# A change to a kernel

A Trainium2 kernel in raw Bass. Each change is traced through the code before it is run; then its result is given, and at the end why.

## The kernel

This version passes the check below. Parts that the changes do not touch are left out, as marked.

~~~python
from contextlib import ExitStack
import concourse.bass as bass
from concourse import mybir
F32 = mybir.dt.float32
F32R = mybir.dt.float32r
F16 = mybir.dt.float16
BF16 = mybir.dt.bfloat16
ALU = mybir.AluOpType
ACT = mybir.ActivationFunctionType
AX_X = mybir.AxisListType.X
P = 128
EPS = 1e-6
QUANT_EPS = 1e-5
ROUND = 12582912.0
def build(nc, x, cond, w, out):
    B, S, D = x.shape
    C = cond.shape[1]
    F = w["gate_w"].shape[0]
    H = 16
    DH = D // H
    SCALE = (H / D) ** 0.5
    KD = D // P
    KF = F // P
    TT = S // P
# ... lines 25 to 30 left out
    NCH = 2 * KF
    HALF = S // 2
    STEPS = 2 * H
# ... lines 34 to 36 left out
    GROUP = 4
# ... lines 38 to 41 left out
    T_OP = (T_OT + 3, T_OT + 4)
    T_SQ2, T_XN2, T_XT2, T_H2, T_HH2, T_HL2 = [T_OT + n for n in (6, 7, 8, 9, 10, 10)]
# ... lines 44 to 50 stand in the diff
    NG = H // GROUP
    KINDS = ("attn_gamma_w", "attn_beta_w", "ffn_gamma_w", "ffn_beta_w", "norm_w", "attn_alpha_w", "ffn_alpha_w")
    NSC = 5
    with ExitStack() as ctx:
        def sb(name, shape, dt=F32):
            return ctx.enter_context(nc.sbuf_tensor(name, shape, dt))
# ... lines 57 to 64 left out
        x2_d = nc.dram_tensor("x2_d", (B, S, D), F32).ap()
        wqkv = [sb(f"wqkv{i}", [P, KD, 3 * D], F32R) for i in range(2)]
# ... lines 67 to 73 stand in the diff
        half_pow = sb("half_pow", [P, TT], F32)
        condr = sb("condr", [B, C])
        condT = sb("condT", [C, B])
        p32 = sb("p32", [P, NP_BUF, 2 * S])
# ... lines 78 to 82 left out
        cur = sb("cur", [P, 2, NSC * KD])
        wabs = sb("wabs", [P, 1])
        wmean = sb("wmean", [P, 1])
        winv = sb("winv", [P, 1])
        wdeq = sb("wdeq", [P, 1])
        xa = sb("xa", [P, TT, D])
        xr = sb("xr", [P, TT, D])
        x1 = sb("x1", [P, TT, D])
        al = sb("al", [P, 3 * D])
        arow = al[0:B, :]
        obrow = xr[0:B, 0, :]
# ... lines 94 to 103 stand in the diff
        negmax = sb("negmax", [P, H, TT])
# ... lines 105 to 110 left out
        th = sb("th", [P, 2, HALF])
        ug = sb("ug", [P, 2, HALF])
        xt = [t[:, :, :].rearrange("p n t -> p (n t)") for t in (th, ug)]
        xn_flat = xn[:, :, :].rearrange("p t d -> p (t d)")
# ... lines 115 to 148 stand in the diff
        xa_load xr_load al_load sq1 ms1 rs1 xn1 xt1 h32_1 hh1 hl1
        qk_mm qk_h qk_r qk_m qk_l v_mm v_h parts0_st parts1_st v_st stack0_ld stack1_ld v0_ld v1_ld
# ... lines 151 to 159 left out
        def need(eng, name, per, b, k):
            v = b * per + k
            if isinstance(v, int) and (v <= 0 or b >= B):
                return
            eng.wait_ge(s[name], v)
# ... lines 165 to 169 left out
        def run_pipeline(eng, iteration):
            for i in range(-1, B + 1):
                iteration(i, i >= 1, 0 <= i < B, i + 1 < B)
        def timeline(i, prev, here, prep):
            there = (prep, here, prev)
            def at(z, t):
                return [i + 1 - t // STEPS] if t % STEPS == z and there[t // STEPS] else []
            def stream(z, t0):
                third = next(n for n in range(3) if t0 <= z + n * STEPS < t0 + STEPS)
                return [(i + 1 - third, z + third * STEPS - t0)] if there[third] else []
# ... lines 180 to 190 stand in the diff
                     [t[:, :, :].rearrange("p k n -> p (k n)")[:, 512 * g:512 * g + 512] for t in dst])
                    for g in range(len(tiles) // 4)]
        def cols(raw):
            return lambda r, k: raw[:, r, k * P:(k + 1) * P]
        WG = (groups(cols(raw_qkvo), 3 * KD, KD, wqkv)
# ... lines 196 to 202 stand in the diff
        @block.sync
        def _(sp):
            def need_sp(name, per, b, k):
                need(sp, name, per, b, k)
                past(sp, b)
            sp.dma_start(condr[:, :], cond).then_inc(s["cond_load"], 16)
# ... lines 209 to 222 left out
                need_sp("st_mm", 2 * STEPS, b - 1, HT * 4 * (tile + 1))
# ... lines 224 to 229 left out
                need_sp("pv_mm", NG * KT, b - 1, NG * KT // 2 * (tile + 1))
# ... lines 231 to 241 left out
            def store_parts(b, j):
                need_sp("qk_l", 2 * KD, b, j + 1)
                sp.dma_start(parts_d[bass.ds(b, 1), j % 2, :, (j // 2) * P:(j // 2 + 1) * P, :].rearrange("o n p t -> p (o n) t"),
                             qk3[:, j % 2, :, :]).then_inc(s[f"parts{j % 2}_st"], 16)
            def store_x2(b):
                need_sp("x2_", 2, b, 2)
# ... lines 248 to 257 stand in the diff
                    sp.dma_start(xa[:, :, :], rows_of(x, nxt)).then_inc(s["xa_load"], 16)
                if not isinstance(i, int) or i >= 2:
                    store_x2(i - 2)
                if prev:
                    need_sp("x1_", 2, last, 0)
                    sp.dma_start(xr[:, :, :], rows_of(x, last)).then_inc(s["xr_load"], 16)
# ... lines 264 to 274 left out
                if prep:
# ... lines 276 to 282 left out
                    sp.dma_start(v_d[bass.ds(nxt, 1), :, :, :, :].rearrange("o p t h w -> p (o t h w)"), v3[:, :, :, :]).then_inc(s["v_st"], 16)
                    v_load(nxt, 0)
                if here:
                    shift(i, 3)
# ... lines 287 to 311 stand in the diff
        def _(pool):
            pool.memset(ident[:, :], 0.0).then_inc(s["ident_set"], 1)
            pool.memset(ident_bf[:, :], 0.0).then_inc(s["ident_set"], 1)
# ... lines 315 to 340 left out
            def a_low(b, n):
                need(pool, "ah", NCH, b, n + 1)
                need(pool, "y_mm", NCH, b, n - 1)
                pool.tensor_tensor(a2[1][:, n % 2, :], a32[:, n % 2, :], a2[0][:, n % 2, :].bitcast(F32), ALU.subtract).then_inc(s["a_lo"], 1)
            def iteration(i, *there):
                at, stream = timeline(i, *there)
                for z in range(STEPS):
                    for b in at(z, T_SQ1):
                        rstd(b, 1)
                    for b in at(z, T_SQ2):
# ... lines 351 to 357 stand in the diff
                        h_lo(b, 2, hs)
# ... lines 359 to 361 left out
                    if isinstance(i, int) and i == -1 and z == T_V[1] + 3:
                        pool.wait_ge(s["wt_lo"], len(WG))
                        pool.wait_ge(s["qk_l"], 2 * KD)
                        pool.memset(kst[KROWS:KROWS + NPART, :, :], 1.0).then_inc(s["kones"], 1)
# ... lines 366 to 397 stand in the diff
                for g, (_, dst) in enumerate(gs):
                    act.wait_ge(s[t_sem], g + 1)
                    act.copy(dst[0], wbank[g % 4][:, :]).then_inc(s[hi_sem], 1)
# ... lines 401 to 414 left out
            def o_out(b, g):
                need(act, "pv_mm", NG * KT, b, KT * (g + 1))
                need(act, "o_tr", NG, b, g)
                act.copy(oraw[:, :], pvb[:, :]).then_inc(s["o_raw"], 1)
            def tanh(b, n):
                need(act, "gh_mm", NCH, b, n + 1)
# ... lines 421 to 427 stand in the diff
                act.copy(a2[0][:, n % 2, :], a32[:, n % 2, :]).then_inc(s["ah"], 1)
            def qk_high(b, j):
                need(act, "qk_mm", 2 * KD, b, j + 1)
                need(act, f"parts{j % 2}_st", 16 * KD, b, 16 * (j // 2))
                act.copy(qk3[:, j % 2, 0, :], gen[QK_BANK[j]][:, :]).then_inc(s["qk_h"], 1)
            def v_high(b, j):
                need(act, "v_mm", TT // 2, b, j + 1)
                need(act, "v_st", 16, b, 0)
                act.copy(v3[:, 2 * j:2 * j + 2, :, 0:DH], gen[V_BANK[j]][:, :].rearrange("p (t h d) -> p t h d", t=2, h=H)).then_inc(s["v_h"], 1)
            def qk_middle(b, j):
                need(act, "qk_r", 2 * KD, b, j + 1)
                act.copy(qk3[:, j % 2, 1, :], rest[j]).then_inc(s["qk_m"], 1)
            def o_high(b):
# ... lines 441 to 447 stand in the diff
                    for b, m in stream(z, T_PV + 1):
# ... lines 449 to 453 left out
                    for j, t in enumerate(T_V):
                        for b in at(z, t + 1):
# ... lines 456 to 462 stand in the diff
                        for b in at(z, t + 2):
# ... lines 464 to 478 left out
                    for b in at(z, T_HH2):
# ... lines 480 to 506 stand in the diff
            dve.tensor_copy(condT[:, :], gen[0][0:C, 0:B]).then_inc(s["cond_tc"], 1)
            dve.wait_ge(s["cw_t"], 1)
            n_cwT = len(KINDS) * D
            dve.tensor_copy(p32_flat[0:C, n_cw:n_cw + n_cwT], core_flat[0:C, 0:n_cwT]).then_inc(s["cw_tc"], 1)
# ... lines 511 to 519 left out
            def split_lo(gs, hi_sem, lo_sem):
                for g, (_, dst) in enumerate(gs):
                    dve.wait_ge(s[hi_sem], g + 1)
                    dve.tensor_tensor(dst[1], wbank[g % 4][:, :], dst[0].bitcast(F32), ALU.subtract).then_inc(s[lo_sem], 1)
# ... lines 524 to 529 left out
            def affine(b, i, gamma, beta, c):
                for k in range(KD):
                    need(dve, f"xt{i}", KD, b, k + 1)
                    scale = cur[:, c, gamma * KD + k:gamma * KD + k + 1]
# ... lines 534 to 540 left out
            def scaled(name, to, src, col):
                dve.tensor_tensor(tiles(to), tiles(src[:, :]),
                                  al[:, col:col + D].unsqueeze(1).broadcast_to([P, 2, D]), ALU.mult).then_inc(s[name], 1)
# ... lines 544 to 557 left out
            def heads_out(b, g):
# ... lines 559 to 565 left out
                dve.tensor_tensor(o[:, :, g * GROUP * DH:(g + 1) * GROUP * DH].rearrange("p q (h d) -> p q h d", d=DH), pv[:, :, :, 0:DH],
                                  orec[:, :, :].unsqueeze(3).broadcast_to([P, TT, GROUP, DH]), ALU.mult).then_inc(s["o_norm"], 1)
            def qk_rest(b, j):
                need(dve, "qk_h", 2 * KD, b, j + 1)
                dve.tensor_tensor(rest[j], gen[QK_BANK[j]][:, :], qk3[:, j % 2, 0, :], ALU.subtract).then_inc(s["qk_r"], 1)
# ... lines 571 to 577 stand in the diff
                    need(dve, "xr_load", 16, b, 16)
# ... lines 579 to 595 stand in the diff
                need(dve, "y_mm", NCH, b, KF * (c + 1))
# ... lines 597 to 617 stand in the diff
                    for c in range(2):
                        for b in at(z, T_DOWN[KF * (c + 1) - 1] + 1):
                            second_residual(b, c)
                    for b, m in stream(z, T_PV + 2):
                        if m % (2 * KT) == 2 * KT - 1:
                            heads_out(b, m // (2 * KT))
# ... lines 624 to 636 stand in the diff
                        dve.tensor_copy(cur[:, 0, :].unsqueeze(2), table[:, :, bass.ds(b, 1)]).then_inc(s["cur_set"], 1)
# ... lines 638 to 652 left out
                        o_low(b)
# ... lines 654 to 678 stand in the diff
                dve.tensor_reduce(q[0], hb[t % 2], AX_X, ALU.max, apply_absolute_value=True).then_inc(s["amax"], 1)
                need(dve, "amax", TT, b, t + 1)
                dve.tensor_scalar(q[1], q[0], QUANT_EPS, 1.0 / 127.0, ALU.max, ALU.mult).then_inc(s["qscale"], 1)
                need(dve, "qscale", 3 * TT, b, 3 * t + 1)
                dve.reciprocal(q[2], q[1]).then_inc(s["qscale"], 1)
                dve.tensor_scalar(q[3], q[1], wmean[:, 0:1], None, ALU.mult).then_inc(s["qscale"], 1)
                need(dve, "qscale", 3 * TT, b, 3 * t + 3)
                need(dve, "qi_", TT, b, t - 1)
                dve.tensor_scalar(q32[t % 2], hb[t % 2], q[2], ROUND, ALU.mult, ALU.add).then_inc(s["q32_"], 1)
            def q_copy(b, t):
                need(dve, "q_t", TT, b, t + 1)
                need(dve, "d_mm", TT, b, t - 1)
                dve.tensor_scalar(qT[t % 2], qt_bank, 127.0, -128.0, ALU.min, ALU.max).then_inc(s["q_tc"], 1)
            def finish(b, t):
# ... lines 693 to 718 stand in the diff
                passes = [(l[a], r[c]) for l, r in terms for a, c in ((0, 0), (0, 1), (1, 0))]
                for i, (l, r) in enumerate(passes):
                    last = pe.matmul(out_, l, r, start=start and i == 0, stop=stop and i == len(passes) - 1, **kw)
                return last
# ... lines 723 to 739 left out
            def transpose_weights(gs, t_sem, lo_sem):
                for g, (src, _) in enumerate(gs):
                    if gs is WG and g == 4 * KD * KD // 4:
                        pe.wait_ge(s["raw_ffn_load"], 16 * 3)
                    if g >= 4:
                        pe.wait_ge(s[lo_sem], g - 3)
                    for i, a in enumerate(src):
                        last = pe.transpose(wbank[g % 4][:, i * P:(i + 1) * P], a, ident[:, :])
                    last.then_inc(s[t_sem], 1)
# ... lines 749 to 758 left out
            def col(pair, k, a, n):
                return [t[:, k, a:a + n] for t in pair]
# ... lines 761 to 770 left out
            def scores(b, m):
                g, kt, pair = m // (2 * KT), m % (2 * KT) // 2, m % 2
# ... lines 773 to 810 left out
            def turn_o(b):
                need(pe, "o_norm", NG, b, NG)
                need(pe, "a_", NCH, b, 0)
# ... lines 814 to 820 stand in the diff
                    need(pe, "ol", KD, b, KD)
                if c == 1:
# ... lines 823 to 829 stand in the diff
                c, j = n // KF, n % KF
# ... lines 831 to 839 stand in the diff
                c, j = n // KF, n % KF
# ... lines 841 to 846 left out
                for t in range(2):
                    last = exact(gen[Y_BANK][:, t * D:(t + 1) * D],
# ... lines 849 to 868 stand in the diff
                    if not turned:
# ... lines 870 to 909 left out
                            swiglu_down(b, n)
# ... lines 911 to 935 stand in the diff
                    last = pe.transpose(qt_bank[:, j * P:(j + 1) * P], qi[t % 2][:, j * P:(j + 1) * P], ident_bf[:, :])
                last.then_inc(s["q_t"], 1)
            def down(b, t):
                need(pe, "q_tc", TT, b, t + 1)
                need(pe, "final", TT, b, t)
# ... lines 941 to 960 stand in the diff
_INS = ["x", "cond_256"] + ["L0_cond_" + n for n in _L0] + ["L1_cond_" + n for n in _L1]
# ... lines 962 to 976 left out
~~~

## The check

Each version is built for the chip and then run in the instruction-level simulator with its race detector on. The run must end, and the outputs must be finite and agree with the reference within bounds. A version can fail by a data race, a semaphore race, a deadlock, NaN or inf, wrong values, a read of memory that it has not written, or a refusal by the build. The simulator fills memory that was never written with NaN and refuses most reads of bytes that still belong to an earlier tile.

## Change 1, to the kernel above

~~~diff
--- before.py
+++ after.py
@@ -44,7 +44,10 @@
     T_GH = [T_OT + 13 + n - (n > 5) for n in range(NCH)]
     T_DOWN = [t + 2 for t in T_GH]
     T_BIAS = T_OT + 17
-    Z_TERN = 4
+    Z_TERN = 10
+    Z_UP = 29
+    Z_TILES = 30
+    T_SLOTS = 2
     assert T_DOWN[-1] + 1 < 3 * STEPS
     KT = S // P
     NP_BUF = 6
@@ -67,7 +70,7 @@
         wo = [sb(f"wo{i}", [P, KD, D], F32R) for i in range(2)]
         wgh = [sb(f"wgh{i}", [P, KD, 2 * F], F32R) for i in range(2)]
         wout = [sb(f"wout{i}", [P, KF, D], F32R) for i in range(2)]
-        wup = wgh
+        wdown = sb("wdown", [P, KF, D], BF16)
         ident = sb("ident", [P, P], F32)
         ident_bf = sb("ident_bf", [P, P], BF16)
         ones = sb("ones", [P, P], F32)
@@ -94,10 +97,12 @@
         xn = sb("xn", [P, TT, D])
         stat = sb("stat", [P, 2, 3, TT])
         h32 = sb("h32", [P, KD, S])
+        hp_at = nc.sbuf_base
         hp = [sb(f"hp{i}", [P, KD, S], F32R) for i in range(2)]
         hs = [sb(f"hs{i}", [P, KD, S], F32R) for i in range(2)]
         qk3 = sb("qk3", [P, 2, NPART, S], BF16)
         v3 = sb("v3", [P, TT, H, VW])
+        stack_at = nc.sbuf_base
         qst = sb("qst", [P, H, S], BF16)
         kst = sb("kst", [P, H, S], BF16)
         vst = sb("vst", [P, TT, H, VW])
@@ -115,34 +120,46 @@
         rest = xt + [xn_flat[:, 0:S], xn_flat[:, S:2 * S]]
         a32 = sb("a32", [P, 2, HALF])
         a2 = [sb(f"a2{i}", [P, 2, HALF], F32R) for i in range(2)]
-        wdown = vst[:, :, :, :].rearrange("p t h w -> p (t h w)").bitcast(BF16)[:, 0:KF * D].rearrange("p (k n) -> p k n", n=D)
-        ge = p32
-        hb = [qst[:, 4 * i:4 * i + 4, :].bitcast(F32).rearrange("p a b -> p (a b)") for i in range(2)]
-        q32 = [qst[:, 8 + 4 * i:12 + 4 * i, :].bitcast(F32).rearrange("p a b -> p (a b)") for i in range(2)]
-        qi = [kst[:, 2 * i:2 * i + 2, :].rearrange("p a b -> p (a b)") for i in range(2)]
-        qT = [kst[:, 4 + 2 * i:6 + 2 * i, :].rearrange("p a b -> p (a b)") for i in range(2)]
+        wup = [nc.alloc_sbuf_tensor_at(f"wup{n}", [P, KD, 2 * F], F32R, offset=stack_at + n * H * S * 2) for n in range(2)]
+        raw_hp = nc.alloc_sbuf_tensor_at("raw_hp", [P, 2 * KD * S], F32, offset=hp_at)
+        v3_flat = v3[:, :, :, :].rearrange("p t h w -> p (t h w)")
+        vst_all = vst[:, :, :, :].rearrange("p t h w -> p (t h w)")
+        raw_up = [v3_flat.rearrange("p (n i) -> p n i", i=D), raw_hp[:, :].rearrange("p (n i) -> p n i", i=D)]
+        raw_down = v3_flat[:, 0:KD * F]
+        tern = raw_hp[:, 0:KD * F // 2].bitcast(BF16)
+        tiles_p32 = [p32[:, n, :] for n in range(NP_BUF)]
+        ge = tiles_p32[0].rearrange("p (c t) -> p c t", c=2)
+        hb, q32 = tiles_p32[1:3], tiles_p32[3:5]
+        xn_b = tiles_p32[5].rearrange("p (t d) -> p t d", d=D)
+        xr_b = vst_all[:, 0:TT * D].rearrange("p (t d) -> p t d", d=D)
+        x1_b = vst_all[:, TT * D:2 * TT * D].rearrange("p (t d) -> p t d", d=D)
+        h32_b = qk3[:, :, :, :].rearrange("p a n t -> p (a n t)")[:, 0:2 * KD * S].bitcast(F32).rearrange("p (k t) -> p k t", k=KD)
+        qi = [v3_flat.bitcast(BF16)[:, F * n:F * (n + 1)] for n in range(2)]
+        qT = [v3_flat.bitcast(BF16)[:, F * (2 + n):F * (3 + n)] for n in range(2)]
         qs = sb("qs", [P, TT, 4])
         stage_q = qst[:, :, :].rearrange("p h t -> p (h t)").bitcast(F32)
         stage_k = kst[:, :, :].rearrange("p h t -> p (h t)").bitcast(F32)
         raw_qkvo = stage_q[:, 0:4 * KD * D].rearrange("p (n i) -> p n i", i=D)
         raw_out = stage_q[:, 4 * KD * D:4 * KD * D + KD * F].rearrange("p (n i) -> p n i", i=F)
         raw_gh = stage_k.rearrange("p (n i) -> p n i", i=D)
-        raw_up = stage_q.rearrange("p (n i) -> p n i", i=D)
-        raw_down = stage_k[:, 0:KD * F]
-        tern_t = stage_k[:, KD * F:2 * KD * F]
-        tern = tern_t.bitcast(BF16)[:, 0:KD * F]
         core = ps("core", [P, 4, 512])
         smb = [core[:, n, :] for n in range(2)]
         stb = [core[:, 2 + n, :] for n in range(2)]
         core_flat = core[:, :, :].rearrange("p a b -> p (a b)")
         pvb = ps("pvb", [P, 512])
         gen = [ps(f"gen{i}", [P, 512]) for i in range(3)]
-        xt_bank = gen[0][:, 0:KD * P]
-        down_bank = gen[1][:, 0:D]
+        xt_bank = gen[1][:, 0:KD * P]
+        down_bank = gen[1][:, D:2 * D]
         qt_bank = pvb[:, :].bitcast(BF16)
         XT_BANK, QK_BANK, V_BANK, OT_BANK, OP_BANK = (2, 0), (0, 1, 1, 2), (0, 2), (0, 1), (1, 2)
         Y_BANK = 2
         wbank = gen + [pvb]
+        up_bank = smb + stb
+        tern_bank = gen[1][:, :].bitcast(BF16)
+        def two_banks(b, pair):
+            return (0, 2) if b == B - 1 else pair
+        def gh_bank(b, n):
+            return gen[0] if b == B - 1 else gen[n % 2]
         names = """past raw_ffn_load raw_up_load raw_down_load raw_qkvo_load cond_load ob_load ident_set consts_set cond_t cond_tc cw_t cw_tc
         tab_mm tab_copy row_mm row_copy row_ob alpha_stored kones
         wt_t wt_hi wt_lo cur_set cur2_set
@@ -180,11 +197,21 @@
             return at, stream
         L_SQ3, L_XN3, L_XT3, L_H3, L_HH3 = -3, -2, -2, -1, -1
         L_Q, L_QT, L_DOWN = 0, 1, 2
-        def tiles_at(i, prev, here, nxt):
-            def at(z, lag):
-                n = (z - lag) // TT
-                return [(i + n, (z - lag) % TT)] if (here, nxt, prev)[n] else []
+        FIRST_TILE = L_SQ3
+        N_BETWEEN = STEPS - Z_TILES + STEPS
+        def tile_at(step):
+            def at(lag):
+                n = step - lag
+                return [(n // TT, n % TT)] if 0 <= n < B * TT else []
             return at
+        def run_between(i, z, first_half, second_half):
+            n = z - Z_TILES if i == B - 1 else z + STEPS - Z_TILES if i == B else -1
+            if n >= 0:
+                (first_half, second_half)[n % T_SLOTS](tile_at(FIRST_TILE + n // T_SLOTS))
+        def run_after(first_half, second_half):
+            for step in range(FIRST_TILE + N_BETWEEN // T_SLOTS, B * TT + L_DOWN):
+                first_half(tile_at(step))
+                second_half(tile_at(step))
         def groups(raw, rows, kchunks, dst):
             tiles = [(r, k) for k in range(kchunks) for r in range(rows)]
             return [([raw(r, k) for r, k in tiles[4 * g:4 * g + 4]],
@@ -196,7 +223,7 @@
               + groups(cols(raw_qkvo[:, 3 * KD:4 * KD, :]), KD, KD, wo)
               + groups(cols(raw_gh), 2 * KF, KD, wgh)
               + groups(cols(raw_out), KD, KF, wout))
-        WG_UP = groups(cols(raw_up), 2 * KF, KD, wup)
+        WG_UP = groups(lambda r, k: raw_up[r // KF][:, r % KF, k * P:(k + 1) * P], 2 * KF, KD, wup)
         block = ctx.enter_context(nc.Block())
         def rows_of(t, b):
             return t[bass.ds(b, 1), :, :].rearrange("o (t p) d -> p (o t) d", p=P)
@@ -248,10 +275,9 @@
                 sp.dma_start(rows_of(x2_d, b), x1[:, :, :]).then_inc(s["x2_st"], 16)
             def iteration(i, prev, here, prep):
                 last, nxt = i - 1, i + 1
-                if not here and prev:
-                    sp.wait_ge(s["st_mm"], 2 * STEPS * B)
+                if i == B - 1:
+                    sp.wait_ge(s["v_st"], 16 * B)
                     sp.dma_start(raw_down.rearrange("p (r i) -> p r i", i=F), w["down_w"].rearrange("(r p) i -> p r i", p=P)).then_inc(s["raw_down_load"], 16)
-                    sp.dma_start(raw_up, w["up_w"].rearrange("(r p) i -> p r i", p=P)).then_inc(s["raw_up_load"], 16)
                 if prep:
                     need_sp("sq1", TT, nxt, 0)
                     need_sp("xn1", TT, nxt, 0)
@@ -287,25 +313,34 @@
                 if prep:
                     shift(nxt, 0)
                     stack(nxt, 1)
+                if i == B - 1:
+                    sp.wait_ge(s["tern_t_"], 2)
+                    for n in range(2):
+                        sp.dma_start(raw_up[n], w["up_w"][n * F:(n + 1) * F, :].rearrange("(r p) i -> p r i", p=P)).then_inc(s["raw_up_load"], 16)
+                for z in range(STEPS):
+                    run_between(i, z, first_half, second_half)
                 if prev and not here:
                     store_x2(last)
-            run_pipeline(sp, iteration)
-            sp.wait_ge(s["x2_st"], 16 * B)
             def tile_of(t, b, n):
                 return t[bass.ds(b, 1), n * P:(n + 1) * P, :].rearrange("o p d -> p (o d)")
-            def iteration_b(i, *there):
-                at = tiles_at(i, *there)
-                for z in range(TT):
-                    for b, t in at(z, L_SQ3):
-                        need_sp("xn3", TT, b, t + 1 - TT)
-                        sp.dma_start(xa[:, t, :], tile_of(x2_d, b, t)).then_inc(s[f"x2_ld{t}"], 16)
-                    for b, t in at(z, L_DOWN):
-                        need_sp("final", TT, b, t + 1)
-                        sp.dma_start(tile_of(out, b, t), x1[:, t, :]).then_inc(s[f"out_st{t}"], 16)
-                    for b, t in at(z, 0):
-                        need_sp("final", TT, b, t + 1 - TT)
-                        sp.dma_start(xr[:, t, :], tile_of(x2_d, b, t)).then_inc(s[f"xr_ld{t}"], 16)
-            run_pipeline(sp, iteration_b)
+            def first_half(at):
+                for b, t in at(L_SQ3):
+                    if t == 0:
+                        sp.wait_ge(s["x2_st"], 16 * (b + 1))
+                        sp.wait_ge(s["xn1"], TT * B)
+                    need_sp("xn3", TT, b, t + 1 - TT)
+                    sp.dma_start(xa[:, t, :], tile_of(x2_d, b, t)).then_inc(s[f"x2_ld{t}"], 16)
+                for b, t in at(L_DOWN):
+                    need_sp("final", TT, b, t + 1)
+                    sp.dma_start(tile_of(out, b, t), x1_b[:, t, :]).then_inc(s[f"out_st{t}"], 16)
+            def second_half(at):
+                for b, t in at(0):
+                    if b == 0 and t == 0:
+                        sp.wait_ge(s["pv_mm"], NG * KT * B)
+                    need_sp("final", TT, b, t + 1 - TT)
+                    sp.dma_start(xr_b[:, t, :], tile_of(x2_d, b, t)).then_inc(s[f"xr_ld{t}"], 16)
+            run_pipeline(sp, iteration)
+            run_after(first_half, second_half)
             for t in range(TT):
                 sp.wait_ge(s[f"out_st{t}"], 16 * B)
         @block.gpsimd
@@ -351,7 +386,8 @@
                         rstd(b, 2)
                     for n, t in enumerate(T_GH):
                         for b in at(z, t + 1):
-                            a_low(b, n)
+                            if b != B - 1:
+                                a_low(b, n)
                     for b in at(z, T_HL1):
                         h_lo(b, 1, hp)
                     for b in at(z, T_HL2):
@@ -366,32 +402,38 @@
                         pool.wait_ge(s["kones"], 1)
                     for b in at(z, T_BIAS):
                         bias(b)
-            run_pipeline(pool, iteration)
+                    for n, t in enumerate(T_GH):
+                        for b in at(z, t):
+                            if b == B - 1:
+                                a_low(b, n)
+                    run_between(i, z, first_half, second_half)
             def rstd_b(b, t):
                 need(pool, "sq3", TT, b, t + 1)
                 past(pool, b)
-                pool.tensor_scalar(stat[:, 0, 1, t:t + 1], stat[:, 0, 0, t:t + 1], 1.0 / D, EPS, ALU.mult, ALU.add).then_inc(s["ms3"], 1)
+                pool.tensor_scalar(stat[:, 1, 1, t:t + 1], stat[:, 1, 0, t:t + 1], 1.0 / D, EPS, ALU.mult, ALU.add).then_inc(s["ms3"], 1)
                 need(pool, "ms3", TT, b, t + 1)
-                pool.tensor_tensor(stat[:, 0, 2, t:t + 1], stat[:, 0, 1, t:t + 1], half_pow[:, 0:1], ALU.pow).then_inc(s["rs3"], 1)
+                pool.tensor_tensor(stat[:, 1, 2, t:t + 1], stat[:, 1, 1, t:t + 1], half_pow[:, 0:1], ALU.pow).then_inc(s["rs3"], 1)
             def h_lo_b(b, t):
                 need(pool, "hh3", TT, b, t + 1)
                 a = slice(t * P, (t + 1) * P)
-                pool.tensor_tensor(hs[1][:, :, a], h32[:, :, a], hs[0][:, :, a].bitcast(F32), ALU.subtract).then_inc(s["hl3"], 1)
+                pool.tensor_tensor(hp[1][:, :, a], h32_b[:, :, a], hp[0][:, :, a].bitcast(F32), ALU.subtract).then_inc(s["hl3"], 1)
             def integers(b, t):
+                if b == 0 and t == 0:
+                    pool.wait_ge(s["up_t"], len(WG_UP))
                 need(pool, "q32_", TT, b, t + 1)
                 need(pool, "q_t", TT, b, t - 1)
                 past(pool, b)
                 pool.tensor_scalar(qi[t % 2], q32[t % 2], -ROUND, 1.0, ALU.add, ALU.mult).then_inc(s["qi_"], 1)
-            def iteration_b(i, *there):
-                at = tiles_at(i, *there)
-                for z in range(TT):
-                    for b, t in at(z, L_SQ3):
-                        rstd_b(b, t)
-                    for b, t in at(z, L_HH3):
-                        h_lo_b(b, t)
-                    for b, t in at(z, L_Q):
-                        integers(b, t)
-            run_pipeline(pool, iteration_b)
+            def first_half(at):
+                for b, t in at(L_SQ3):
+                    rstd_b(b, t)
+                for b, t in at(L_HH3):
+                    h_lo_b(b, t)
+            def second_half(at):
+                for b, t in at(L_Q):
+                    integers(b, t)
+            run_pipeline(pool, iteration)
+            run_after(first_half, second_half)
         @block.scalar
         def _(act):
             def split_hi(gs, t_sem, hi_sem, lo_sem):
@@ -421,7 +463,7 @@
                 if n == 0:
                     need(act, "qk_l", 2 * KD, b + 2, 2)
                 need(act, "u_", NCH, b, n - 1)
-                act.activation(th[:, n % 2, :], gen[n % 2][:, 0:HALF], ACT.Tanh, scale=0.5).then_inc(s["tanh_"], 1)
+                act.activation(th[:, n % 2, :], gh_bank(b, n)[:, 0:HALF], ACT.Tanh, scale=0.5).then_inc(s["tanh_"], 1)
             def a_high(b, n):
                 need(act, "a_", NCH, b, n + 1)
                 need(act, "y_mm", NCH, b, n - 1)
@@ -441,7 +483,7 @@
                 need(act, "gh_mm", NCH, b, 0)
                 for k in range(KD):
                     need(act, "o_t", KD, b, k + 1)
-                    act.copy(hs[0][:, k, :], gen[OT_BANK[k]][:, :]).then_inc(s["oh"], 1)
+                    act.copy(hs[0][:, k, :], gen[two_banks(b, OT_BANK)[k]][:, :]).then_inc(s["oh"], 1)
             def iteration(i, *there):
                 at, stream = timeline(i, *there)
                 for z in range(STEPS):
@@ -456,7 +498,8 @@
                             v_high(b, j)
                     for n, t in enumerate(T_GH):
                         for b in at(z, t + 1):
-                            tanh(b, n)
+                            if b != B - 1:
+                                tanh(b, n)
                     for b, m in stream(z, T_ST):
                         exp(b, m)
                     for j, t in enumerate(T_QK):
@@ -480,27 +523,46 @@
                         h_hi(b, 2, hs)
                     for n, t in enumerate(T_GH):
                         for b in at(z, t + 1):
-                            a_high(b, n)
+                            if b != B - 1:
+                                a_high(b, n)
+                    for n, t in enumerate(T_GH):
+                        for b in at(z, t):
+                            if b == B - 1:
+                                tanh(b, n)
+                                a_high(b, n)
+                    for n in range(len(WG_UP) // 2):
+                        if i * STEPS + z == (B - 1) * STEPS + Z_UP + n:
+                            split_up(n)
+                    run_between(i, z, first_half, second_half)
+            def split_up(n):
+                for g in (2 * n, 2 * n + 1):
+                    act.wait_ge(s["up_t"], g + 1)
+                    act.copy(WG_UP[g][1][0], up_bank[g % 4]).then_inc(s["up_hi"], 1)
+            def first_half(at):
+                for b, t in at(L_HH3):
+                    if b == 0 and t == 0:
+                        act.wait_ge(s["up_t"], len(WG_UP))
+                    need(act, "h32_3", KD * TT, b, KD * (t + 1))
+                    need(act, "v2_mm", 2 * TT, b, 2 * (t + 1 - TT))
+                    a = slice(t * P, (t + 1) * P)
+                    act.copy(hp[0][:, :, a], h32_b[:, :, a]).then_inc(s["hh3"], 1)
+                for b, t in at(L_SQ3):
+                    if b == 0 and t == 0:
+                        act.wait_ge(s["pv_mm"], NG * KT * B)
+                    need(act, f"x2_ld{t}", 16, b, 16)
+                    need(act, "xt3", TT, b, t + 1 - TT)
+                    act.activation(xn_b[:, t, :], xa[:, t, :], ACT.Square, accum_out=stat[:, 1, 0, t:t + 1]).then_inc(s["sq3"], 1)
+                for b, t in at(0):
+                    gelu(b, t, 0)
+            def second_half(at):
+                for b, t in at(0):
+                    gelu(b, t, 1)
+            def gelu(b, t, c):
+                need(act, "g_mm", 2 * TT, b, 2 * t + c + 1)
+                need(act, "hmul", 2 * TT, b, 2 * t + c - 1)
+                act.activation(ge[:, c, :], smb[c], ACT.Gelu).then_inc(s["gelu"], 1)
             run_pipeline(act, iteration)
-            split_hi(WG_UP, "up_t", "up_hi", "up_lo")
-            def iteration_b(i, *there):
-                at = tiles_at(i, *there)
-                for z in range(TT):
-                    for b, t in at(z, L_HH3):
-                        need(act, "h32_3", KD * TT, b, KD * (t + 1))
-                        need(act, "v2_mm", 2 * TT, b, 2 * (t + 1 - TT))
-                        a = slice(t * P, (t + 1) * P)
-                        act.copy(hs[0][:, :, a], h32[:, :, a]).then_inc(s["hh3"], 1)
-                    for b, t in at(z, L_SQ3):
-                        need(act, f"x2_ld{t}", 16, b, 16)
-                        need(act, "xt3", TT, b, t + 1 - TT)
-                        act.activation(xn[:, t, :], xa[:, t, :], ACT.Square, accum_out=stat[:, 0, 0, t:t + 1]).then_inc(s["sq3"], 1)
-                    for b, t in at(z, 0):
-                        for c in range(2):
-                            need(act, "g_mm", 2 * TT, b, 2 * t + c + 1)
-                            need(act, "hmul", 2 * TT, b, 2 * t + c - 1)
-                            act.activation(ge[:, c, 0:S], smb[c], ACT.Gelu).then_inc(s["gelu"], 1)
-            run_pipeline(act, iteration_b)
+            run_after(first_half, second_half)
         @block.vector
         def _(dve):
             dve.wait_ge(s["cond_t"], 1)
@@ -571,7 +633,7 @@
             def o_low(b):
                 for k in range(KD):
                     need(dve, "oh", KD, b, k + 1)
-                    dve.tensor_tensor(hs[1][:, k, :], gen[OT_BANK[k]][:, :], hs[0][:, k, :].bitcast(F32), ALU.subtract).then_inc(s["ol"], 1)
+                    dve.tensor_tensor(hs[1][:, k, :], gen[two_banks(b, OT_BANK)[k]][:, :], hs[0][:, k, :].bitcast(F32), ALU.subtract).then_inc(s["ol"], 1)
             def first_residual(b, c):
                 if c == 0:
                     need(dve, "al_load", 16, b, 16)
@@ -579,17 +641,17 @@
                     need(dve, "x2_st", 16, b, 0)
                     need(dve, "qk_l", 2 * KD, b + 1, 2 * KD)
                 need(dve, "oproj", 2, b, c + 1)
-                scaled("xt_", xt[c], gen[OP_BANK[c]], 0)
+                scaled("xt_", xt[c], gen[two_banks(b, OP_BANK)[c]], 0)
                 need(dve, "xt_", 2, b, c + 1)
                 dve.tensor_tensor(x1[:, 2 * c:2 * c + 2, :], tiles(xt[c]), xr[:, 2 * c:2 * c + 2, :], ALU.add).then_inc(s["x1_"], 1)
             def swiglu(b, n):
                 need(dve, "tanh_", NCH, b, n + 1)
                 dve.scalar_tensor_tensor(out=ug[:, n % 2, :], in0=th[:, n % 2, :], scalar=1.0,
-                                         in1=gen[n % 2][:, 0:HALF], op0=ALU.add, op1=ALU.mult).then_inc(s["u_"], 1)
+                                         in1=gh_bank(b, n)[:, 0:HALF], op0=ALU.add, op1=ALU.mult).then_inc(s["u_"], 1)
                 need(dve, "u_", NCH, b, n + 1)
                 need(dve, "a_lo", NCH, b, n - 1)
                 dve.scalar_tensor_tensor(out=a32[:, n % 2, :], in0=ug[:, n % 2, :], scalar=0.5,
-                                         in1=gen[n % 2][:, HALF:2 * HALF], op0=ALU.mult, op1=ALU.mult).then_inc(s["a_"], 1)
+                                         in1=gh_bank(b, n)[:, HALF:2 * HALF], op0=ALU.mult, op1=ALU.mult).then_inc(s["a_"], 1)
             def second_residual(b, c):
                 if c == 0:
                     need(dve, "x1b", 1, b, 1)
@@ -597,21 +659,29 @@
                 scaled("yt", h32[:, c, :], gen[Y_BANK], D)
                 need(dve, "yt", 2, b, c + 1)
                 dve.tensor_tensor(x1[:, 2 * c:2 * c + 2, :], tiles(h32[:, c, :]), x1[:, 2 * c:2 * c + 2, :], ALU.add).then_inc(s["x2_"], 1)
-            def ternary_weights():
-                dve.wait_ge(s["raw_down_load"], 16)
-                dve.tensor_reduce(wabs[:, :], raw_down, AX_X, ALU.add, apply_absolute_value=True).then_inc(s["wsum"], 1)
-                dve.wait_ge(s["wsum_mm"], 1)
-                dve.tensor_scalar(wmean[:, :], pvb[:, 0:1], 1.0 / (D * F), QUANT_EPS, ALU.mult, ALU.max).then_inc(s["wq_"], 1)
-                dve.wait_ge(s["wq_"], 1)
-                dve.reciprocal(winv[:, :], wmean[:, :]).then_inc(s["wq_"], 1)
-                dve.wait_ge(s["wq_"], 2)
-                dve.tensor_scalar(tern_t, raw_down, winv[:, 0:1], 1.0, ALU.mult, ALU.min).then_inc(s["wq_"], 1)
-                dve.wait_ge(s["wq_"], 3)
-                dve.tensor_scalar(raw_down, tern_t, -1.0, ROUND, ALU.max, ALU.add).then_inc(s["wq_"], 1)
-                dve.wait_ge(s["wq_"], 4)
-                dve.tensor_scalar(tern, raw_down, ROUND, None, ALU.subtract).then_inc(s["tern"], 1)
-                dve.wait_ge(s["tern_t_"], 1)
-                dve.tensor_copy(wdown[:, :, :].rearrange("p k n -> p (k n)"), core_flat[:, 0:KD * P * KF // 2].bitcast(BF16)).then_inc(s["tern_c"], 1)
+            def ternary_weights(step):
+                if step == 0:
+                    dve.wait_ge(s["raw_down_load"], 16)
+                    dve.tensor_reduce(wabs[:, :], raw_down, AX_X, ALU.add, apply_absolute_value=True).then_inc(s["wsum"], 1)
+                if step == 1:
+                    dve.wait_ge(s["wsum_mm"], 1)
+                    dve.tensor_scalar(wmean[:, :], gen[1][:, 0:1], 1.0 / (D * F), QUANT_EPS, ALU.mult, ALU.max).then_inc(s["wq_"], 1)
+                    dve.wait_ge(s["wq_"], 1)
+                    dve.reciprocal(winv[:, :], wmean[:, :]).then_inc(s["wq_"], 1)
+                    dve.wait_ge(s["wq_"], 2)
+                    dve.tensor_scalar(raw_down, raw_down, winv[:, 0:1], 1.0, ALU.mult, ALU.min).then_inc(s["wq_"], 1)
+                    dve.wait_ge(s["wq_"], 3)
+                    dve.tensor_scalar(raw_down, raw_down, -1.0, ROUND, ALU.max, ALU.add).then_inc(s["wq_"], 1)
+                    dve.wait_ge(s["wq_"], 4)
+                    dve.tensor_scalar(tern, raw_down, ROUND, None, ALU.subtract).then_inc(s["tern"], 1)
+                if step >= 2:
+                    n = step - 2
+                    dve.wait_ge(s["tern_t_"], n + 1)
+                    dve.tensor_copy(wdown[:, n * KF // 2:(n + 1) * KF // 2, :].rearrange("p k n -> p (k n)"), tern_bank).then_inc(s["tern_c"], 1)
+            def split_up(n):
+                for g in (2 * n, 2 * n + 1):
+                    dve.wait_ge(s["up_hi"], g + 1)
+                    dve.tensor_tensor(WG_UP[g][1][1], up_bank[g % 4], WG_UP[g][1][0].bitcast(F32), ALU.subtract).then_inc(s["up_lo"], 1)
             def iteration(i, *there):
                 at, stream = timeline(i, *there)
                 for z in range(STEPS):
@@ -624,13 +694,12 @@
                     for g, t in enumerate(T_TURN):
                         for b in at(z, t):
                             shift_parts(b, g)
-                    if isinstance(i, int) and i == B and z == Z_TERN:
-                        ternary_weights()
                     for b, m in stream(z, T_MAX):
                         maxima(b, 2 * m)
                     for n, t in enumerate(T_GH):
                         for b in at(z, t + 1):
-                            swiglu(b, n)
+                            if b != B - 1:
+                                swiglu(b, n)
                     for b, m in stream(z, T_MAX):
                         maxima(b, 2 * m + 1)
                     for b in at(z, T_XN1):
@@ -654,25 +723,36 @@
                     for j, t in enumerate(T_QK):
                         for b in at(z, t + 1):
                             qk_rest(b, j)
-            run_pipeline(dve, iteration)
-            split_lo(WG_UP, "up_hi", "up_lo")
+                    if i == B - 1 and 0 <= z - Z_TERN < 4:
+                        ternary_weights(z - Z_TERN)
+                    for n, t in enumerate(T_GH):
+                        for b in at(z, t):
+                            if b == B - 1:
+                                swiglu(b, n)
+                    for n in range(len(WG_UP) // 2):
+                        if i * STEPS + z == (B - 1) * STEPS + Z_UP + n:
+                            split_up(n)
+                    run_between(i, z, first_half, second_half)
             def norm_b(b, t):
                 if t == 0:
                     need(dve, "h32_3", KD * TT, b, 0)
                     dve.tensor_copy(cur[:, 0, :].unsqueeze(2), table[:, :, bass.ds(b, 1)]).then_inc(s["cur_set"], 1)
                 need(dve, "rs3", TT, b, t + 1)
-                dve.tensor_scalar(xn[:, t, :], xa[:, t, :], stat[:, 0, 2, t:t + 1], None, ALU.mult).then_inc(s["xn3"], 1)
+                dve.tensor_scalar(xn_b[:, t, :], xa[:, t, :], stat[:, 1, 2, t:t + 1], None, ALU.mult).then_inc(s["xn3"], 1)
             def scale_b(b, t):
+                if b == 0 and t == 0:
+                    for n in range(2):
+                        dve.wait_ge(s[f"parts{n}_st"], 16 * KD * B)
                 need(dve, "xt3", TT, b, t + 1)
                 if t == 0:
                     need(dve, "cur_set", 1, b, B + 1)
                 for k in range(KD):
-                    dve.tensor_scalar(h32[:, k, t * P:(t + 1) * P], xt_bank[:, k * P:(k + 1) * P], cur[:, 0, 4 * KD + k:4 * KD + k + 1],
+                    dve.tensor_scalar(h32_b[:, k, t * P:(t + 1) * P], xt_bank[:, k * P:(k + 1) * P], cur[:, 0, 4 * KD + k:4 * KD + k + 1],
                                       None, ALU.mult).then_inc(s["h32_3"], 1)
             def h_mul(b, t, c):
                 need(dve, "gelu", 2 * TT, b, 2 * t + c + 1)
                 need(dve, "v2_mm", 2 * TT, b, 2 * t + c + 1)
-                dve.tensor_tensor(hb[t % 2][:, c * S:(c + 1) * S], stb[c], ge[:, c, 0:S], ALU.mult).then_inc(s["hmul"], 1)
+                dve.tensor_tensor(hb[t % 2][:, c * S:(c + 1) * S], stb[c], ge[:, c, :], ALU.mult).then_inc(s["hmul"], 1)
             def quantise(b, t):
                 need(dve, "hmul", 2 * TT, b, 2 * t + 2)
                 q = [qs[:, t, n:n + 1] for n in range(4)]
@@ -693,26 +773,26 @@
                 need(dve, "d_mm", TT, b, t + 1)
                 need(dve, f"xr_ld{t}", 16, b, 16)
                 need(dve, f"out_st{t}", 16, b, 0)
-                dve.scalar_tensor_tensor(out=x1[:, t, :], in0=down_bank, scalar=qs[:, t, 3:4],
-                                         in1=xr[:, t, :], op0=ALU.mult, op1=ALU.add).then_inc(s["final"], 1)
-            def iteration_b(i, *there):
-                at = tiles_at(i, *there)
-                for z in range(TT):
-                    for b, t in at(z, L_H3):
-                        scale_b(b, t)
-                    for b, t in at(z, L_XN3):
-                        norm_b(b, t)
-                    for b, t in at(z, 0):
-                        h_mul(b, t, 0)
-                    for b, t in at(z, L_DOWN):
-                        finish(b, t)
-                    for b, t in at(z, 0):
-                        h_mul(b, t, 1)
-                    for b, t in at(z, L_QT):
-                        q_copy(b, t)
-                    for b, t in at(z, 0):
-                        quantise(b, t)
-            run_pipeline(dve, iteration_b)
+                dve.scalar_tensor_tensor(out=x1_b[:, t, :], in0=down_bank, scalar=qs[:, t, 3:4],
+                                         in1=xr_b[:, t, :], op0=ALU.mult, op1=ALU.add).then_inc(s["final"], 1)
+            def first_half(at):
+                for b, t in at(L_H3):
+                    scale_b(b, t)
+                for b, t in at(L_XN3):
+                    norm_b(b, t)
+                for b, t in at(0):
+                    h_mul(b, t, 0)
+                for b, t in at(L_DOWN):
+                    finish(b, t)
+            def second_half(at):
+                for b, t in at(0):
+                    h_mul(b, t, 1)
+                for b, t in at(L_QT):
+                    q_copy(b, t)
+                for b, t in at(0):
+                    quantise(b, t)
+            run_pipeline(dve, iteration)
+            run_after(first_half, second_half)
         @block.tensor
         def _(pe):
             def exact(out_, terms, start=True, stop=True, **kw):
@@ -814,7 +894,7 @@
                 need(pe, "v_h", TT // 2, b + 1, TT // 2)
                 for k in range(KD):
                     for t in range(TT):
-                        last = pe.transpose(gen[OT_BANK[k]][:, t * P:(t + 1) * P], o[:, t, k * P:(k + 1) * P], ident[:, :])
+                        last = pe.transpose(gen[two_banks(b, OT_BANK)[k]][:, t * P:(t + 1) * P], o[:, t, k * P:(k + 1) * P], ident[:, :])
                     last.then_inc(s["o_t"], 1)
             def project_o(b, c):
                 if c == 0:
@@ -823,7 +903,7 @@
                     need(pe, "yt", 2, b, 0)
                     need(pe, "h32_1", KD, b + 2, 1)
                 for t in range(2):
-                    last = exact(gen[OP_BANK[c]][:, t * D:(t + 1) * D],
+                    last = exact(gen[two_banks(b, OP_BANK)[c]][:, t * D:(t + 1) * D],
                                  [(col(oT, k, (2 * c + t) * P, P), col(wo, k, 0, D)) for k in range(KD)])
                 last.then_inc(s["oproj"], 1)
             def gate_hidden(b, n):
@@ -831,9 +911,9 @@
                 if n == 0:
                     need(pe, "hl2", KD, b, KD)
                     need(pe, "v_h", TT // 2, b + 2, 1)
-                need(pe, "a_", NCH, b, n - 1)
+                need(pe, "a_", NCH, b, n if b == B - 1 else n - 1)
                 for k2 in range(2):
-                    last = exact(gen[n % 2][:, k2 * HALF:(k2 + 1) * HALF],
+                    last = exact(gh_bank(b, n)[:, k2 * HALF:(k2 + 1) * HALF],
                                  [(col(wgh, k, k2 * F + j * P, P), col(hs, k, c * HALF, HALF)) for k in range(KD)])
                 last.then_inc(s["gh_mm"], 1)
             def swiglu_down(b, n):
@@ -849,20 +929,34 @@
                                  [([p[:, n % 2, t * P:(t + 1) * P] for p in a2], [p[:, j, :] for p in wout])],
                                  start=(j == 0 and t == 0), stop=(j == KF - 1), skip_group_check=True)
                 last.then_inc(s["y_mm"], 1)
-            def ternary_weights():
-                pe.wait_ge(s["wsum"], 1)
-                pe.matmul(pvb[:, 0:1], ones[:, :], wabs[:, :], start=True, stop=True).then_inc(s["wsum_mm"], 1)
-                pe.wait_ge(s["tern"], 1)
-                down_t = core_flat[:, 0:KD * P * KF // 2].bitcast(BF16)
-                for j in range(KF):
-                    for r in range(KD):
-                        last = pe.transpose(down_t[:, (j * KD + r) * P:(j * KD + r + 1) * P], tern[:, r * F + j * P:r * F + (j + 1) * P], ident_bf[:, :])
-                last.then_inc(s["tern_t_"], 1)
+            def ternary_weights(step):
+                if step == 0:
+                    pe.wait_ge(s["xt_"], 2 * (B - 1))
+                    pe.wait_ge(s["wsum"], 1)
+                    pe.matmul(gen[1][:, 0:1], ones[:, :], wabs[:, :], start=True, stop=True).then_inc(s["wsum_mm"], 1)
+                if step >= 2:
+                    n = step - 2
+                    pe.wait_ge(s["tern"], 1)
+                    if n == 1:
+                        pe.wait_ge(s["tern_c"], 1)
+                    for j in range(KF // 2):
+                        for r in range(KD):
+                            a = r * F + (n * KF // 2 + j) * P
+                            last = pe.transpose(tern_bank[:, (j * KD + r) * P:(j * KD + r + 1) * P], tern[:, a:a + P], ident_bf[:, :])
+                    last.then_inc(s["tern_t_"], 1)
+            def turn_up(n):
+                if n == 0:
+                    pe.wait_ge(s["raw_up_load"], 16 * 2)
+                    pe.wait_ge(s["exp_"], 2 * STEPS * B)
+                for g in (2 * n, 2 * n + 1):
+                    if g >= 4:
+                        pe.wait_ge(s["up_lo"], g - 3)
+                    for c, a in enumerate(WG_UP[g][0]):
+                        last = pe.transpose(up_bank[g % 4][:, c * P:(c + 1) * P], a, ident[:, :])
+                    last.then_inc(s["up_t"], 1)
             def iteration(i, *there):
                 at, stream = timeline(i, *there)
                 for z in range(STEPS):
-                    if isinstance(i, int) and i == B and z == Z_TERN:
-                        ternary_weights()
                     turned = [(b, g) for g, t in enumerate(T_TURN) for b in at(z, t)]
                     for b, g in turned:
                         shift_turn(b, g)
@@ -911,25 +1005,29 @@
                     for b, m in stream(z, T_PV + 1):
                         if m % (2 * KT) == 2 * KT - 1:
                             turn_group(b, m // (2 * KT))
-            run_pipeline(pe, iteration)
-            pe.wait_ge(s["x2_"], 2 * B)
-            pe.wait_ge(s["raw_up_load"], 16)
-            transpose_weights(WG_UP, "up_t", "up_lo")
-            pe.wait_ge(s["up_lo"], len(WG_UP))
-            pe.wait_ge(s["tern_c"], 1)
+                    if i == B - 1 and 0 <= z - Z_TERN < 4:
+                        ternary_weights(z - Z_TERN)
+                    for n in range(len(WG_UP) // 2):
+                        if i * STEPS + z == (B - 1) * STEPS + Z_UP + n:
+                            turn_up(n)
+                    run_between(i, z, first_half, second_half)
             def norm_t_b(b, t):
                 need(pe, "xn3", TT, b, t + 1)
                 need(pe, "h32_3", KD * TT, b, KD * t)
                 for k in range(KD):
-                    last = pe.transpose(xt_bank[:, k * P:(k + 1) * P], xn[:, t, k * P:(k + 1) * P], ident[:, :])
+                    last = pe.transpose(xt_bank[:, k * P:(k + 1) * P], xn_b[:, t, k * P:(k + 1) * P], ident[:, :])
                 last.then_inc(s["xt3"], 1)
             def unit(b, t, c):
                 if c == 0:
+                    if b == 0 and t == 0:
+                        pe.wait_ge(s["up_lo"], len(WG_UP))
                     need(pe, "hl3", TT, b, t + 1)
                 for bank, first, sem_, free in ((smb[c], F, "g_mm", "gelu"), (stb[c], 0, "v2_mm", "hmul")):
                     need(pe, free, 2 * TT, b, 2 * t + c - 1)
-                    exact(bank, [(col(hs, k, t * P, P), col(wup, k, first + c * S, S)) for k in range(KD)]).then_inc(s[sem_], 1)
+                    exact(bank, [(col(hp, k, t * P, P), col(wup, k, first + c * S, S)) for k in range(KD)]).then_inc(s[sem_], 1)
             def q_transpose(b, t):
+                if b == 0 and t == 0:
+                    pe.wait_ge(s["o_norm"], NG * B)
                 need(pe, "qi_", TT, b, t + 1)
                 need(pe, "q_tc", TT, b, t)
                 for j in range(KF):
@@ -941,20 +1039,20 @@
                 for j in range(KF):
                     last = pe.matmul(down_bank, qT[t % 2][:, j * P:(j + 1) * P], wdown[:, j, :], start=(j == 0), stop=(j == KF - 1))
                 last.then_inc(s["d_mm"], 1)
-            def iteration_b(i, *there):
-                at = tiles_at(i, *there)
-                for z in range(TT):
-                    for b, t in at(z, 0):
-                        unit(b, t, 0)
-                    for b, t in at(z, L_DOWN):
-                        down(b, t)
-                    for b, t in at(z, 0):
-                        unit(b, t, 1)
-                    for b, t in at(z, L_QT):
-                        q_transpose(b, t)
-                    for b, t in at(z, L_XT3):
-                        norm_t_b(b, t)
-            run_pipeline(pe, iteration_b)
+            def first_half(at):
+                for b, t in at(0):
+                    unit(b, t, 0)
+                for b, t in at(L_DOWN):
+                    down(b, t)
+            def second_half(at):
+                for b, t in at(0):
+                    unit(b, t, 1)
+                for b, t in at(L_QT):
+                    q_transpose(b, t)
+                for b, t in at(L_XT3):
+                    norm_t_b(b, t)
+            run_pipeline(pe, iteration)
+            run_after(first_half, second_half)
 _L0 = ("attn_gamma_w", "attn_beta_w", "W_q", "W_k", "W_v", "W_o", "attn_alpha_w", "ffn_gamma_w", "ffn_beta_w",
        "gate_w", "hidden_w", "out_w", "out_b", "ffn_alpha_w")
 _L1 = ("norm_w", "up_w", "down_w")
~~~

### Trace

1. Hunks in order.
 - Constants: `Z_TERN = 10`, `Z_UP = 29`, `Z_TILES = 30`, `T_SLOTS = 2`.
 - Own BF16 `wdown`; aliases `wup` over qst/kst, `raw_hp` over hp, `raw_up` over v3 and hp, `ge/hb/q32/xn_b` over p32, `xr_b/x1_b` over vst, `h32_b` over qk3, `qi/qT` over v3.
 - PSUM: `xt_bank = gen[1][:, 0:KD * P]`, `down_bank = gen[1][:, D:2 * D]`, `tern_bank` in gen[1], `up_bank` over core; the last batch is moved to gen[0]/gen[2].
 - Timeline: `tile_at`, `run_between`, `run_after`, and matching changes on all five engines. Ternary work moves to i = B-1, and the up-weight split to z = 29 onward.

2. Shapes. The code gives KD = 2, D = 256, TT = 4, S = 512 and F = 2*S = 1024, so KF = 8. `wup[n]` is 2*2048*4 = 16384 B; qst is 16*512*2 = 16384 B, so the offset step matches. `raw_hp` is 8192 B, equal to two hp tensors of 4096 B. v3 is 4*16*32 floats = 2048, since pv shows VW = 32, which fits raw_down (2048), raw_up[0] (8 rows of 256) and four 1024-element BF16 slices. xr_b plus x1_b is 2048 floats in vst. h32_b takes 2048 BF16 of qk3. All fit.

3. Are the aliased bytes free at first write?
 - raw_down into v3 waits `v_st` 16*B, so the last v3 store is complete.
 - `raw_up` waits `tern_t_` 2, after PE has read tern.
 - wup over qst/kst is written after `up_t`, and PE waits `exp_` 2*STEPS*B before the first up transpose.
 - xn_b waits `pv_mm` NG*KT*B; xr_b waits the same count.
 - h32_b waits both `parts*_st` at 16*KD*B.
 - hp[0] and qi wait `up_t` len(WG_UP) = 8.
 These close.

4. Ternary. PE waits `xt_` 2*(B-1) before writing gen[1], so the first residual of B-2 has read it. Each half moves 4*2*128 = 1024 BF16 = 2 KiB, one bank. Half 1 waits `tern_c` 1. The removed wait on tern_c before `down`: q_copy, which `q_tc` signals, follows both wdown copies in the VectorE FIFO, which covers wdown. Could gate_hidden(B-2, 1) overwrite gen[1] before the second copy? T_OT and the score waits are left out, so this stays undecided.

5. Up split. There are 32 tiles, 8 groups, 4 values of n: z = 29, 30, 31, then i = B, z = 0. Groups 4 and 5 need up_lo 1 and 2, produced at z = 29. No cycle. Whether all exp are issuable by z = 29 depends on T_ST, which is left out.

6. Could SP deadlock on `x2_st`? N_BETWEEN = 34, so steps -3..13 run inside the pipeline. Tile (B-1, 0) is loaded at step 4(B-1)-3. `store_x2(last)` follows the SP loop of i = B. With B = 8 the step is 25, in run_after, behind the store. With B of 5 or less it would block. B is not printed; the 17 interleaved steps fit a larger B.

7. Last-batch SwiGLU in one bank. gate_hidden n waits `a_` n. n = 5 and n = 6 share z = T_OT+18. a_high(6) waits y_mm 5, from down(4) at T_OT+19. PE reaches that through gate_hidden(7), which needs a_ 7, and that depends on tanh(6) but not on a_high(6). PE's run_between at T_OT+18 needs only gelu/hmul of earlier half-steps. No cycle appears.

8. gen[1] in the tile phase. At step s PE runs unit(s,0), down(s-2), unit(s,1), q_transpose(s-1), norm_t_b(s+2). VectorE runs scale_b(s+1), norm_b(s+2), h_mul(s,0), finish(s-2), then the second half. scale_b reads columns 0..255 of gen[1] and down writes 256..511: the bytes are disjoint, but both lie in one 2 KiB bank and the same quadrants. Is `down(s-2)` ordered after `scale_b(s+1)`?

9. Take s = 2. scale_b(3) starts once `xt3` reaches 4, from norm_t_b(3) at the end of PE step 1. PE then runs unit(2,0), which waits hl3 3 (tile 2), gelu 3 and hmul 3, that is (1,0). down(0) waits q_tc 1, from q_copy(0) in VectorE step 1, and final 0. After q_copy(0) VectorE still has quantise(1) before scale_b(3). No PE wait covers h32_3 of tile 3 before down(0); the first is norm_t_b(4), `need(pe, "h32_3", KD * TT, b, KD * t)`, after down. The pair is unordered.

10. The reverse pair: finish(0) reads gen[1] columns 256..511 in step 2, and norm_t_b(4) writes columns 0..255. norm_t_b waits xn3 5 and h32_3 8, both raised before finish on VectorE. unit(2,1) waits hmul 4, from (1,1), and q_transpose(1) waits q_tc 1. None follows finish(0), so this too is unordered. A middle trip, s = 8, is the same with larger counts: down(6) waits q_tc 7 and final 6, while scale_b(9) comes later on VectorE.

11. Does it matter with disjoint columns? The Trainium skill's PSUM page says that a TensorE write and a VectorE access to one bank and quadrant at once raise a collision, disjoint columns included, and that guarding must be by bank and quadrant. In the printed code before the change xt_bank was gen[0] and down_bank gen[1], two banks. The data itself is safe from `start`: that flag clears bits, not bytes, and down's eight matmuls are contiguous on PE.

12. Remaining banks: smb/stb are freed by gelu/hmul; qt_bank waits o_norm NG*B and q_tc. The last batch's OT, OP, XT and GH uses of gen[0]/gen[2] follow each other through ol, xt_, hl2 and a_. The stat and cur slots used by norm 2 are left out.

13. Weighing. The unguarded sharing of gen[1] between down/scale_b and norm_t_b/finish follows from printed lines. It is met at s = 2, or earlier for norm_t_b only where finish is already active. If only overlapping bytes were compared, the pair would not count and a pass is plausible. The other open points (T_ST, B, stat) look deliberately arranged and show no printed fault. The forecast is a PSUM bank conflict.

Verdict before the run: it fails with a data race (chance of passing: 45 in 100).

### Result

The version failed with a data race.

~~~text
PsumBankConflict: PSUM bank conflict (core 0): DVE READ(gen1) and the earlier PE WRITE(gen1) both use PSUM bank 6, partitions 0-31, and nothing orders them: the earlier instruction is PE instruction #4695 and engine DVE is only synchronized with PE instructions through #4675.
Prior Instruction I-14900 :  PE Matmult out=[dt.float32@gen1_set+256:[[512, 128], [1, 256]]] in=[dt.bfloat16@wdown_set+1792:[[2048, 128], [1, 256]], dt.bfloat16@v3_set+2944:[[4096, 128], [1, 128]]] start_tensor_calc=False stop_tensor_calc=True tile_size=(128, 128) tile_position=(0, 0)  update:S[d_mm]++1
Current Instruction I-7360 : DVE TensorScalarPtr wait:S[xt3]>=4 out=[dt.float32@qk3_set+384:[[1536, 128], [1, 128]]] in=[dt.float32@gen1_set:[[512, 128], [1, 128]], dt.float32@cur_set+8:[[20, 128], [1, 1]]] op0=AluOpType.mult reverse0=False op1=AluOpType.bypass reverse1=False apply_transpose=False is_tensor_scalar_addr=False is_scalar_tensor_tensor=False is_tensor_tensor_scan=False negate_second_output=False  update:S[h32_3]++1
~~~

## Trying a fix

Trace step 9 found it: `wdown_set+1792` is the last matmul of `down` for tile 0, and the read waiting `xt3` 4, writing `qk3_set+384`, is `scale_b` for tile 3. Step 10's `finish`/`norm_t_b` pair needs the same ordering by bank.

~~~diff
--- before.py
+++ after.py
@@ -1015,4 +1015,5 @@
                 need(pe, "xn3", TT, b, t + 1)
                 need(pe, "h32_3", KD * TT, b, KD * t)
+                need(pe, "final", TT, b, t + 1 + L_XT3 - L_DOWN)
                 for k in range(KD):
                     last = pe.transpose(xt_bank[:, k * P:(k + 1) * P], xn_b[:, t, k * P:(k + 1) * P], ident[:, :])
@@ -1037,4 +1038,5 @@
                 need(pe, "q_tc", TT, b, t + 1)
                 need(pe, "final", TT, b, t)
+                need(pe, "h32_3", KD * TT, b, min(KD * (t + L_DOWN - L_H3 + 1), KD * TT * (B - b)))
                 for j in range(KF):
                     last = pe.matmul(down_bank, qT[t % 2][:, j * P:(j + 1) * P], wdown[:, j, :], start=(j == 0), stop=(j == KF - 1))
~~~

`down` of tile g now follows `scale_b` of g+3, capped at the last tile, and `norm_t_b` of g follows `finish` of g-4. With the existing waits, gen[1] alternates between the engines. Each awaited VectorE step depends only on earlier TensorE work, so no cycle appears, even where `a_high(6)` blocks ScalarE until the next z. The left-out waits and later faults hidden by this one remain the risk. Chance of passing: 80 in 100.

The patched version passed the check.

The pass confirms that no conflict or deadlock remains in the simulator; it was not run on a chip. The patch cures the fault, giving up the overlap of `down` with `scale_b` and of `norm_t_b` with `finish`. The two waits were tested together, so neither is proven alone. The forecast's "depends only on earlier TensorE work" is false: `finish` also waits `xr_ld` and `out_st`, from DMAs that SP issues.

## Why change 1 failed

The rule is the one that step 11 takes from the PSUM page: two engines in one bank and quadrant need an order, whatever the columns. Before the change separate banks for `xt_bank` and `down_bank` kept these lines apart, so no wait was needed.

A chip is exposed as well: the page measured collisions at disjoint columns, with error 1004 and mostly wrong reads, when the two engines' accesses overlapped in time. The failing version was not run on a chip either.

The trace in hindsight. Step 9 decided it, and steps 8 and 11 supplied the shared bank and the rule. Step 10's reverse pair is a second real gap that the failing run did not report; the patched version closes it with the `final` wait.

Step 13's "or earlier for norm_t_b" is an empty case: `finish` first runs at step 2, so nothing earlier exists. The result settles that step's doubt about comparing only overlapping bytes: the checker goes by bank and partitions.

Steps 4, 5, 6 and 12 left points open on unprinted lines (T_OT, T_ST, B, stat and cur). The patched version keeps those lines, so its pass clears them for the simulator only. Step 7 is false in "needs only gelu/hmul": PE's half-steps also wait `hl3` and `q_tc`, or `qi_`, `xn3` and `h32_3`. Those too are raised in earlier half-steps, so its finding of no cycle stands for the failing version. The patch makes `down` wait on a `scale_b` of its own half-step, and the pass shows no deadlock there.

To carry over. When a change moves two PSUM regions into one bank and quadrant, check that every cross-engine pair of accesses there is ordered, in both directions, even where their columns are disjoint.
